# Re-timing of the block-transposed input path of the first layer (normalise, bias, store, reload, statistics) across the sync, Pool and Vector queues

A Trainium2 kernel in raw Bass, reviewed for correctness before it was run.

## The reference

~~~python
import numpy as np
import jax
import jax.numpy as jnp
def _softmax(x, axis=-1):
    return jax.nn.softmax(x, axis=axis)
def _gelu(x):
    return jax.nn.gelu(x, approximate=True)
def _silu(x):
    return jax.nn.silu(x)
def _sigmoid(x):
    return jax.nn.sigmoid(x)
def _layernorm(x, axis=-1, eps=1e-05):
    m = jnp.mean(x, axis=axis, keepdims=True)
    v = jnp.var(x, axis=axis, keepdims=True)
    return (x - m) / jnp.sqrt(v + eps)
def _scatter_add(tgt, idx, src, axis=0):
    return tgt.at[idx].add(src)
def _segment_sum(src, seg, n):
    return jax.ops.segment_sum(src, seg, n)
kernel_name = 'mk_cond_seq_d2_seqx_r4_d72e26'
def setup_inputs(seed: int=0):
    np.random.seed(seed)
    _w = jnp.asarray
    def _rec_inputs():
        import jax
        import jax.numpy as jnp
        _rk = jax.random.key(seed)
        x = 7.22e-05 + 1 * jax.random.normal(jax.random.fold_in(_rk, 1), (32, 256, 256), jnp.float32)
        _lenS = 256 - jax.random.randint(jax.random.fold_in(_rk, 7), (32,), 0, max(1, 256 // 4) + 1, jnp.int32)
        _lenS2 = 256 - jax.random.randint(jax.random.fold_in(_rk, 8), (32,), 0, max(1, 256 // 4) + 1, jnp.int32)
        cond_2048 = 0.00386106 + 1.00199 * jax.random.normal(jax.random.fold_in(_rk, 11), (32, 512), jnp.float32)
        _validS = jnp.arange(256)[None, :] < _lenS[:, None]
        _validS2 = jnp.arange(256)[None, :] < _lenS2[:, None]
        _causal = jnp.tril(jnp.ones((256, 256), dtype=bool))
        mask_BxS_ff1 = jnp.where(jnp.ones((32, 256), dtype=bool), 1.0, 0.0).astype(jnp.float32)
        mask_BxS_ik0 = jnp.where(jnp.broadcast_to(_validS[:, :], (32, 256)), 0, 1).astype(jnp.int32)
        return (x, cond_2048, mask_BxS_ff1, mask_BxS_ik0)
    x, cond_2048, mask_BxS_ff1, mask_BxS_ik0 = _rec_inputs()
    def _L0_cond_setup():
        import jax, jax.numpy as jnp
        import numpy as np
        B, T, D, H, TE = (8, 256, 256, 16, 512)
        LN_EPS = 1e-05
        def layer_norm(x, w, b):
            m = jnp.mean(x, axis=-1, keepdims=True)
            v = jnp.var(x, axis=-1, keepdims=True)
            return (x - m) / jnp.sqrt(v + LN_EPS) * w + b
        key = jax.random.key(seed)
        ks = jax.random.split(key, 8)
        s = lambda k, sh: jax.random.normal(k, sh, jnp.float32) * 0.02
        return dict(x=jax.random.normal(ks[0], (B, T, D), jnp.float32), emb=jax.random.normal(ks[1], (B, TE), jnp.float32), src_mask=jnp.ones((B, T), jnp.float32), norm_w=jnp.ones((D,), jnp.float32), norm_b=jnp.zeros((D,), jnp.float32), q_w=s(ks[2], (D, D)), q_b=jnp.zeros((D,), jnp.float32), k_w=s(ks[3], (D, D)), k_b=jnp.zeros((D,), jnp.float32), v_w=s(ks[4], (D, D)), v_b=jnp.zeros((D,), jnp.float32), emb_w=s(ks[5], (TE, 2 * D)), emb_b=jnp.zeros((2 * D,), jnp.float32), sb_norm_w=jnp.ones((D,), jnp.float32), sb_norm_b=jnp.zeros((D,), jnp.float32), out_w=s(ks[6], (D, D)), out_b=jnp.zeros((D,), jnp.float32))
    _L0_cond_all = _L0_cond_setup()
    _L0_cond_in = {k: v for k, v in _L0_cond_all.items() if k in ('norm_w', 'norm_b', 'q_w', 'q_b', 'k_w', 'k_b', 'v_w', 'v_b', 'emb_w', 'emb_b', 'sb_norm_w', 'sb_norm_b', 'out_w', 'out_b')}
    del _L0_cond_all
    def _L1_cond_setup():
        import jax, jax.numpy as jnp
        import numpy as np
        H = 16
        LN_EPS = 1e-05
        def _layernorm(x, scale, bias):
            mu = jnp.mean(x, axis=-1, keepdims=True)
            var = jnp.var(x, axis=-1, keepdims=True)
            return (x - mu) * jax.lax.rsqrt(var + LN_EPS) * scale + bias
        key = jax.random.key(seed)
        ks = jax.random.split(key, 8)
        B, T, D, E = (4, 1024, 256, 512)
        s = 0.02
        return {'x': jax.random.normal(ks[0], (B, T, D), jnp.float32), 'emb': jax.random.normal(ks[1], (B, E), jnp.float32), 'src_mask': jax.random.randint(ks[2], (B, T), 0, 2).astype(jnp.int32), 'norm_scale': jnp.ones((D,), jnp.float32), 'norm_bias': jnp.zeros((D,), jnp.float32), 'Wq': jax.random.normal(ks[3], (D, D), jnp.float32) * s, 'bq': jnp.zeros((D,), jnp.float32), 'Wk': jax.random.normal(ks[4], (D, D), jnp.float32) * s, 'bk': jnp.zeros((D,), jnp.float32), 'Wv': jax.random.normal(ks[5], (D, D), jnp.float32) * s, 'bv': jnp.zeros((D,), jnp.float32), 'film_emb_W': jax.random.normal(ks[6], (E, 2 * D), jnp.float32) * s, 'film_emb_b': jnp.zeros((2 * D,), jnp.float32), 'film_norm_scale': jnp.ones((D,), jnp.float32), 'film_norm_bias': jnp.zeros((D,), jnp.float32), 'film_out_W': jax.random.normal(ks[7], (D, D), jnp.float32) * s, 'film_out_b': jnp.zeros((D,), jnp.float32)}
    _L1_cond_all = _L1_cond_setup()
    _L1_cond_in = {k: v for k, v in _L1_cond_all.items() if k in ('norm_scale', 'norm_bias', 'Wq', 'bq', 'Wk', 'bk', 'Wv', 'bv', 'film_emb_W', 'film_emb_b', 'film_norm_scale', 'film_norm_bias', 'film_out_W', 'film_out_b')}
    del _L1_cond_all
    return {'x': x, 'cond_2048': cond_2048, 'mask_BxS_ff1': mask_BxS_ff1, 'mask_BxS_ik0': mask_BxS_ik0, 'L0_cond_norm_w': _L0_cond_in['norm_w'], 'L0_cond_norm_b': _L0_cond_in['norm_b'], 'L0_cond_q_w': _L0_cond_in['q_w'], 'L0_cond_q_b': _L0_cond_in['q_b'], 'L0_cond_k_w': _L0_cond_in['k_w'], 'L0_cond_k_b': _L0_cond_in['k_b'], 'L0_cond_v_w': _L0_cond_in['v_w'], 'L0_cond_v_b': _L0_cond_in['v_b'], 'L0_cond_emb_w': _L0_cond_in['emb_w'], 'L0_cond_emb_b': _L0_cond_in['emb_b'], 'L0_cond_sb_norm_w': _L0_cond_in['sb_norm_w'], 'L0_cond_sb_norm_b': _L0_cond_in['sb_norm_b'], 'L0_cond_out_w': _L0_cond_in['out_w'], 'L0_cond_out_b': _L0_cond_in['out_b'], 'L1_cond_norm_scale': _L1_cond_in['norm_scale'], 'L1_cond_norm_bias': _L1_cond_in['norm_bias'], 'L1_cond_Wq': _L1_cond_in['Wq'], 'L1_cond_bq': _L1_cond_in['bq'], 'L1_cond_Wk': _L1_cond_in['Wk'], 'L1_cond_bk': _L1_cond_in['bk'], 'L1_cond_Wv': _L1_cond_in['Wv'], 'L1_cond_bv': _L1_cond_in['bv'], 'L1_cond_film_emb_W': _L1_cond_in['film_emb_W'], 'L1_cond_film_emb_b': _L1_cond_in['film_emb_b'], 'L1_cond_film_norm_scale': _L1_cond_in['film_norm_scale'], 'L1_cond_film_norm_bias': _L1_cond_in['film_norm_bias'], 'L1_cond_film_out_W': _L1_cond_in['film_out_W'], 'L1_cond_film_out_b': _L1_cond_in['film_out_b']}
def reference(x, cond_2048, mask_BxS_ff1, mask_BxS_ik0, L0_cond_norm_w, L0_cond_norm_b, L0_cond_q_w, L0_cond_q_b, L0_cond_k_w, L0_cond_k_b, L0_cond_v_w, L0_cond_v_b, L0_cond_emb_w, L0_cond_emb_b, L0_cond_sb_norm_w, L0_cond_sb_norm_b, L0_cond_out_w, L0_cond_out_b, L1_cond_norm_scale, L1_cond_norm_bias, L1_cond_Wq, L1_cond_bq, L1_cond_Wk, L1_cond_bk, L1_cond_Wv, L1_cond_bv, L1_cond_film_emb_W, L1_cond_film_emb_b, L1_cond_film_norm_scale, L1_cond_film_norm_bias, L1_cond_film_out_W, L1_cond_film_out_b):
    import jax
    import jax.numpy as jnp
    def _L0_cond_ref(x, emb, src_mask, norm_w, norm_b, q_w, q_b, k_w, k_b, v_w, v_b, emb_w, emb_b, sb_norm_w, sb_norm_b, out_w, out_b):
        import jax, jax.numpy as jnp
        import numpy as np
        B, T, D, H, TE = (8, 256, 256, 16, 512)
        LN_EPS = 1e-05
        def layer_norm(x, w, b):
            m = jnp.mean(x, axis=-1, keepdims=True)
            v = jnp.var(x, axis=-1, keepdims=True)
            return (x - m) / jnp.sqrt(v + LN_EPS) * w + b
        Bx, Tx, Dx = x.shape
        xn = layer_norm(x, norm_w, norm_b)
        q = (xn @ q_w + q_b).reshape(Bx, Tx, H, -1)
        k = (xn @ k_w + k_b).reshape(Bx, Tx, H, -1)
        att = jnp.einsum('bnhl,bmhl->bnmh', q, k)
        mask = src_mask.reshape(Bx, 1, Tx, 1)
        att = att + (1.0 - mask) * -1000000.0
        att = jax.nn.softmax(att, axis=2)
        v = ((xn @ v_w + v_b) * src_mask[:, :, None]).reshape(Bx, Tx, H, -1)
        y = jnp.einsum('bnmh,bmhl->bnhl', att, v).reshape(Bx, Tx, Dx)
        e = jax.nn.silu(emb) @ emb_w + emb_b
        scale, shift = jnp.split(e[:, None, :], 2, axis=2)
        h = layer_norm(y, sb_norm_w, sb_norm_b) * (1.0 + scale) + shift
        h = jax.nn.silu(h) @ out_w + out_b
        return x + h
    def _L1_cond_ref(x, emb, src_mask, norm_scale, norm_bias, Wq, bq, Wk, bk, Wv, bv, film_emb_W, film_emb_b, film_norm_scale, film_norm_bias, film_out_W, film_out_b):
        import jax, jax.numpy as jnp
        import numpy as np
        H = 16
        LN_EPS = 1e-05
        def _layernorm(x, scale, bias):
            mu = jnp.mean(x, axis=-1, keepdims=True)
            var = jnp.var(x, axis=-1, keepdims=True)
            return (x - mu) * jax.lax.rsqrt(var + LN_EPS) * scale + bias
        B, T, D = x.shape
        dh = D // H
        xn = _layernorm(x, norm_scale, norm_bias)
        q = xn @ Wq + bq
        k = xn @ Wk + bk
        v = xn @ Wv + bv
        mask = (src_mask == 1)[:, :, None]
        k = jnp.where(mask, -jnp.inf, k)
        v = jnp.where(mask, 0.0, v)
        q = q.reshape(B, T, H, dh).transpose(0, 2, 1, 3)
        k = k.reshape(B, T, H, dh).transpose(0, 2, 1, 3)
        v = v.reshape(B, T, H, dh).transpose(0, 2, 1, 3)
        q = jax.nn.softmax(q, axis=-1)
        k = jax.nn.softmax(k, axis=2)
        attn = jnp.einsum('bhse,bhsd->bhed', k, v)
        y = jnp.einsum('bhtd,bhed->bhte', q, attn)
        y = y.transpose(0, 2, 1, 3).reshape(B, T, D)
        emb_out = jax.nn.silu(emb) @ film_emb_W + film_emb_b
        scale, shift = jnp.split(emb_out, 2, axis=-1)
        h = _layernorm(y, film_norm_scale, film_norm_bias) * (1.0 + scale[:, None, :]) + shift[:, None, :]
        h = jax.nn.silu(h) @ film_out_W + film_out_b
        return x + h
    x = _L0_cond_ref(x, cond_2048, mask_BxS_ff1, L0_cond_norm_w, L0_cond_norm_b, L0_cond_q_w, L0_cond_q_b, L0_cond_k_w, L0_cond_k_b, L0_cond_v_w, L0_cond_v_b, L0_cond_emb_w, L0_cond_emb_b, L0_cond_sb_norm_w, L0_cond_sb_norm_b, L0_cond_out_w, L0_cond_out_b)
    x = _L1_cond_ref(x, cond_2048, mask_BxS_ik0, L1_cond_norm_scale, L1_cond_norm_bias, L1_cond_Wq, L1_cond_bq, L1_cond_Wk, L1_cond_bk, L1_cond_Wv, L1_cond_bv, L1_cond_film_emb_W, L1_cond_film_emb_b, L1_cond_film_norm_scale, L1_cond_film_norm_bias, L1_cond_film_out_W, L1_cond_film_out_b)
    return x
_drawn_inputs = setup_inputs
def setup_inputs(seed=0):
    import zlib
    import numpy as np
    out = dict(_drawn_inputs(seed))
    spreads = {'L0_cond_norm_w': (1.0, 0.6),
     'L0_cond_norm_b': (0.0, 0.1),
     'L0_cond_q_b': (0.0, 0.8),
     'L0_cond_k_b': (0.0, 0.8),
     'L0_cond_v_b': (0.0, 0.1),
     'L0_cond_emb_b': (0.0, 0.1),
     'L0_cond_sb_norm_w': (1.0, 0.2),
     'L0_cond_sb_norm_b': (0.0, 0.301),
     'L0_cond_out_b': (0.0, 0.1),
     'L1_cond_norm_scale': (1.0, 0.2),
     'L1_cond_norm_bias': (0.0, 0.1),
     'L1_cond_bq': (0.0, 0.425),
     'L1_cond_bk': (0.0, 0.8),
     'L1_cond_bv': (0.0, 0.1),
     'L1_cond_film_emb_b': (0.0, 0.1),
     'L1_cond_film_norm_scale': (1.0, 0.2),
     'L1_cond_film_norm_bias': (0.0, 0.38),
     'L1_cond_film_out_b': (0.0, 0.1)}
    factors = {'L1_cond_Wk': 2.989}
    for name, (base, spread) in spreads.items():
        noise = np.random.default_rng([zlib.crc32(name.encode()), seed]).standard_normal(out[name].shape)
        drawn = base * np.exp(spread * noise) if base else spread * noise
        out[name] = jnp.asarray(drawn.astype(out[name].dtype))
    for name, factor in factors.items():
        out[name] = (out[name] * factor).astype(out[name].dtype)
    return out
~~~

## The kernel before

This version passed the check below.

Parts that the change does not touch are left out, as marked.

~~~python
from contextlib import ExitStack
import numpy as np
import concourse.bass as bass
from concourse import mybir
F32 = mybir.dt.float32
F32R = mybir.dt.float32r
I32 = mybir.dt.int32
ALU = mybir.AluOpType
ACT = mybir.ActivationFunctionType
AX = mybir.AxisListType
B = 32
T = 256
D = 256
H = 16
DH = 16
E = 512
EPS = 1e-5
NEG = -1.0e30
RING = 4
LAG_M = 13
LAG_S = 28
UNITS = "R0 R1 S0 S1 R2 S2 S3 R3 R4 S4 R5 S5 R6 R7 S6 S7".split()
LAST = (
# ... lines 24 to 26 left out
LOADS = (4, 2, 1, 5)
SHIFTS, MASKS = slice(3, 128, 32), slice(7, 128, 32)
TURNS = B + 5
ROUNDS = B + 6
EARLY = 2
RAMP = (2, 3)
BY_BLOCK = 6
BIASED = 4
BLOCKS = B - 5
# ... lines 36 to 42 left out
def places():
# ... lines 44 to 48 left out
    for kind, n, j in order:
# ... lines 50 to 52 left out
        if count["S"] == 0:
            b = 1 if count["R"] % 2 else 2
        elif kind == "S" and count["R"] == 8 * B:
            b = 0 if b == 1 else 1
        else:
# ... lines 58 to 61 left out
def kernel_body(nc, x, cond, mask_f, mask_i, weights, emb, cols, rows, ident_d, diag_d, fill, out):
    md = nc.dram_tensor("mask_parts", (B, 2, T), F32, kind="Internal").ap()
    xd = nc.dram_tensor("x_biased", (B, 128, 2 * D), F32, kind="Internal").ap()
    nd = nc.dram_tensor("key_mask", (B, T), F32, kind="Internal").ap()
    fd = nc.dram_tensor("y_second", (B, 128, 2 * D), F32, kind="Internal").ap()
    xnd = nc.dram_tensor("x_normed", (B, 128, 2 * D), F32, kind="Internal").ap()
    yd = nc.dram_tensor("y_normed", (B, 128, 2 * D), F32, kind="Internal").ap()
    with ExitStack() as ctx:
        def sb(name, shape, dt=F32, scope=ctx):
            return scope.enter_context(nc.sbuf_tensor("sb_" + name, shape, dt))
        def sem(name):
            return ctx.enter_context(nc.semaphore(name))
        psT = [ctx.enter_context(nc.psum_tensor(f"psT{i}", [128, 1024], F32)) for i in range(2)]
        psMM = ctx.enter_context(nc.psum_tensor("psM", [128, 1024], F32))
# ... lines 76 to 78 left out
        psY = ctx.enter_context(nc.psum_tensor("psY", [128, 512], F32))
        psX = ctx.enter_context(nc.psum_tensor("psX", [128, 512], F32))
# ... lines 81 to 117 left out
        FA = sb("FA", [128, 2, 2, B])
        FB = sb("FB", [128, 2, 2, B])
# ... lines 120 to 122 left out
        BD = sb("BD", [128, 4, 136])
# ... lines 124 to 132 left out
        with ExitStack() as first:
            EW = sb("EW", [128, 2, 4, 2 * D], scope=first)
        with ExitStack() as first:
            P = [sb(f"P{i}", [128, 1024], scope=first) for i in range(4)]
# ... lines 137 to 154 left out
        W = [[w[:, n, :, :] for n in range(3)] + [Wo[l][:, :, :]] for l, w in enumerate((W0, W1))]
# ... lines 156 to 173 left out
        R = [psT[0][:, 0:512], psT[0][:, 512:1024], psT[1][:, 0:512], psT[1][:, 512:1024],
# ... lines 175 to 229 left out
        def _(sp):
            def xload(n):
                sp.dma_start(xt[n % 2][:, :, :], x[n].rearrange("(k p) d -> p k d", p=128)).then_inc(s_x[n % 2], 16)
            def filled(i):
                for w, tile in enumerate((Qs[i], Ks[i])):
                    sp.dma_start(tile[3:128:4, :, :], ones[:, w:w + 1, :].to_broadcast([32, 8, T])).then_inc(p_fill, 16)
            xload(0)
            sp.dma_start(ident[:, :], ident_d).then_inc(s_ld[0], 16)
            sp.dma_start(mrow[:, :], mask_f).then_inc(s_ld[0], 16)
# ... lines 239 to 241 left out
            for n in range(2):
                sp.dma_start(W0[:, n, :, :], weights[:, 0, n]).then_inc(s_lw[n], 16)
            xload(1)
            sp.dma_start(W0[:, 2, :, :], weights[:, 0, 2]).then_inc(s_lw[2], 16)
            sp.dma_start(rb[:, 0, :], rows[0:1, :].to_broadcast([128, D])).then_inc(s_ld[1], 16)
# ... lines 247 to 264 left out
            def parts(n, w):
# ... lines 266 to 278 left out
                sp.dma_start(dst[1 + w:128:4, :, :], qp[w][:, 1, :, :]).then_inc(b, 16)
            def nstore(n):
                sp.wait_ge(s_xn, n + 1)
                sp.dma_start(xnd[n], xs[:, :, :, :, :].rearrange("p a i k c -> p (a i k c)")).then_inc(s_nd, 16)
            def nblocks(n):
                sp.wait_ge(s_nd, 16 * (n - BY_BLOCK + 1))
                if n > BY_BLOCK:
# ... lines 286 to 289 left out
                    sp.dma_start(tile[32 * q:32 * q + 32, :, :], by_block[q]).then_inc(s_nb, 16)
            def c_in(n):
                sp.wait_ge(s_cs, n + 1)
                sp.dma_start(Qs[n % RING][SHIFTS, :, :], ct[:, :]).then_inc(s_cin[n % 2], 16)
            def ystore(n):
                sp.wait_ge(s_y, n + 1)
                sp.dma_start(yd[n], Yn[n % 2][:, :, :, :, :].rearrange("p a i k c -> p (a i k c)")).then_inc(s_yo[n % 2], 16)
            def load(n):
                if n >= 5:
                    sp.wait_ge(e_x1, n - 4)
                if n < BIASED:
                    sp.dma_start(xr[n % 5], x[n].rearrange("(k p) d -> p k d", p=128)).then_inc(e_xr[n % 5], 16)
                else:
                    sp.wait_ge(s_xs, 16 * (n - BIASED + 1))
                    sp.dma_start(xr[n % 5], xd[n].rearrange("p (k d) -> p k d", k=2)).then_inc(e_xr[n % 5], 16)
            def xstore(n):
                sp.wait_ge(s_xb, n - BIASED + 1)
                sp.dma_start(xd[n], xo[:, :, :].rearrange("p k d -> p (k d)")).then_inc(s_xs, 16)
            def yload(n):
                sp.wait_ge(s_yo[n % 2], landed(n, 2))
                if n >= 3:
                    sp.wait_ge(e_f0, n - 2)
                by_block = yd[n].rearrange("(b s) (a e) -> a s b e", s=32, a=4)
                tile = y0[n % 3].rearrange("p k t -> p (k t)").rearrange("p (b e) -> p b e", b=4)
                for q in range(4):
                    sp.dma_start(tile[32 * q:32 * q + 32, :, :], by_block[q]).then_inc(e_y0[n % 3], 16)
            def key_mask(n):
                if n >= 2:
                    sp.wait_ge(e_mk, n - 1)
                sp.dma_start(kr[n % 2][:, 0, :], nd[n:n + 1, :].to_broadcast([128, T])).then_inc(e_kr[n % 2], 16)
            def fstore(n):
                sp.wait_ge(e_f1, n + 1)
                sp.dma_start(fd[n], y1s.rearrange("p a e -> p (a e)")).then_inc(e_fd, 16)
            def fload(n):
                sp.wait_ge(e_fd, 16 * n + 16)
                if n >= 2:
                    sp.wait_ge(e_u1, n - 1)
                by_block = fd[n].rearrange("(b s) (a e) -> a s b e", s=32, a=4)
                tile = y1T[n % 2].rearrange("p b i k s -> p b (i k s)")
                for q in range(4):
                    sp.dma_start(tile[32 * q:32 * q + 32, :, :], by_block[q]).then_inc(e_fl[n % 2], 16)
            def second(t):
                if ok(t + 2):
                    load(t + 2)
                    yload(t + 2)
                if ok(t - 1):
                    key_mask(t - 1)
                if 0 <= t - 4 < BLOCKS:
                    fstore(t - 4)
                    fload(t - 4)
                if t - 6 == B - 1:
                    for i in range(2):
                        sp.wait_ge(e_ob, B + i)
                        sp.dma_start(out[B - 1, 128 * i:128 * i + 128, :], x1[(B - 1) % 7][:, i, :])\
                            .then_inc(e_out[(B - 1) % 7], 16)
                elif ok(t - 6):
                    n = t - 6
                    sp.wait_ge(e_ob, n + 1)
                    sp.dma_start(out[n].rearrange("(k p) d -> p k d", p=128), x1[n % 7]).then_inc(e_out[n % 7], 16)
            for t in range(TURNS):
                if BIASED <= t + 1 < B:
                    xstore(t + 1)
                if ok(t + 2) and t < BY_BLOCK - 1:
                    sp.wait_ge(s_xn, t + 1)
                    xload(t + 2)
                if ok(t + 3) and t >= BY_BLOCK - 1:
                    sp.wait_ge(s_xn, t + 2)
                    xload(t + 3)
                if ok(t - 5):
                    ystore(t - 5)
                if t + 2 == BY_BLOCK:
                    sp.wait_ge(s_xn, t + 2)
                    xload(t + 3)
                if ok(t + 2) and t + 2 > BY_BLOCK:
                    nstore(t + 2)
                if t < RING:
                    sp.wait_ge(p_fill, 32 * t + 32)
                if ok(t):
                    parts(t, 0)
                if ok(t - 2):
                    c_in(t - 2)
                if ok(t):
                    parts(t, 1)
                if t + 2 == BY_BLOCK:
                    nstore(t + 2)
                if ok(t + 2) and t + 2 >= BY_BLOCK:
                    nblocks(t + 2)
                if t + 1 < RING:
                    filled(t + 1)
                if t == 0:
                    others()
                if t == 2:
                    sp.wait_ge(s_md, 32)
                if t == B:
                    for n in range(3):
                        load(n)
                        yload(n)
                if t == B + 1:
                    load(3)
                    yload(3)
                if t == B + 2:
                    sp.wait_ge(s_sT, 8 * (B - 2))
                    key_mask(0)
            for t in range(EARLY, ROUNDS):
                second(t)
            for i in range(7):
                n = B - 1 - (B - 1 - i) % 7
                sp.wait_ge(e_out[i], landed(n, 7) + (16 if n == B - 1 else 0))
        @block.gpsimd
        def _(g):
            g.memset(ph[:, :], -0.5).then_inc(p_pool, 1)
            g.wait_ge(p_pool, 1)
            g.memset(zero[:, :], 0.0).then_inc(p_pool, 1)
            def xnorm(n):
                g.wait_ge(s_st, 4 * n + 4)
                if n >= 1:
                    g.wait_ge(s_xn, n)
                k = slice(0, 2)
                g.tensor_scalar(ve[:, k], mv[:, k, 1], EPS, None, ALU.add).then_inc(s_rs, 1)
                g.wait_ge(s_rs, 3 * n + 1)
                g.tensor_tensor(rs[:, k], ve[:, k], ph[:, :], ALU.pow).then_inc(s_rs, 1)
                g.tensor_scalar(nm[:, k], mv[:, k, 0], -1.0, 0.0, ALU.mult, ALU.add).then_inc(s_rs, 1)
                if n == 1:
                    return
                g.wait_ge(s_rs, 3 * n + 3)
                if n > BY_BLOCK:
                    g.wait_ge(s_nd, 16 * (n - BY_BLOCK))
                elif 1 <= n < BY_BLOCK:
                    g.wait_ge(s_xtr, n)
                for k in range(2):
                    if n < BY_BLOCK:
                        ins = g.tensor_scalar(xn[:, k, :], xt[n % 2][:, k, :], nm[:, k:k + 1], rs[:, k:k + 1],
                                              ALU.add, ALU.mult)
                    else:
                        ins = g.tensor_scalar(xs[:, :, :, k, :].rearrange("p a i c -> p i a c"),
                                              xt[n % 2][:, k, :].rearrange("p (i a c) -> p i a c", i=2, a=4),
                                              nm[:, k:k + 1], rs[:, k:k + 1], ALU.add, ALU.mult)
                ins.then_inc(s_xn, 1)
            def xlow(n):
                g.wait_ge(s_xT, n + 1)
                g.wait_ge(s_vm, n)
                g.tensor_tensor(xT2[:, :, :].bitcast(F32R), xF[:, :, :], xT[:, :, :], ALU.subtract).then_inc(s_xl, 1)
            def ynorm(n):
                g.wait_ge(s_yd, 8 * n + 8)
                if n >= 1:
                    g.wait_ge(s_y, n)
                k = slice(2, 4)
                g.tensor_scalar(ve[:, k], mv[:, k, 1], EPS, None, ALU.add).then_inc(s_yr, 1)
# ... lines 438 to 474 left out
            g.wait_ge(p_pool, 2)
            xnorm(0)
            for i in range(RING):
                ins = g.memset(Vp[i][:, :, :, 16:17], 1.0)
            ins.then_inc(p_pool, 1)
            g.wait_ge(p_pool, 3)
            def xb_(n):
# ... lines 482 to 484 left out
                g.tensor_tensor(xr[n % 5], xr[n % 5], ob0, ALU.add).then_inc(e_xb, 1)
            def xbias(n):
                if n == BIASED:
                    g.wait_ge(s_ld[3], 16 * LOADS[3])
                else:
                    g.wait_ge(s_xs, 16 * (n - BIASED))
                g.wait_ge(s_x[n % 2], landed(n, 2))
                g.tensor_tensor(xo[:, :, :], xt[n % 2][:, :, :], ob0, ALU.add).then_inc(s_xb, 1)
            def hl0_(n):
# ... lines 494 to 496 left out
                g.tensor_tensor(hl[0][n % 2].bitcast(F32R), hb[0][n % 2], hh[0][n % 2], ALU.subtract).then_inc(e_hlp, 1)
            def for_later(t):
                i, part = divmod(t - 10, 2)
                if 0 <= i < 6 and part == 0:
                    g.wait_ge(s_ld[3], 16 * LOADS[3])
                    w = W[1][i // 2][:, i % 2, :]
                    g.tensor_scalar(w, w, col[:, 1, i % 2:i % 2 + 1], 1.0, ALU.mult, ALU.mult).then_inc(s_ws, 1)
                if 1 <= i < 7 and part:
                    i -= 1
                    g.wait_ge(s_wh, i + 1)
                    g.tensor_tensor(W1l[:, i // 2, i % 2, :].bitcast(F32R), W[1][i // 2][:, i % 2, :],
                                    W1h[:, i // 2, i % 2, :], ALU.subtract).then_inc(s_w1, 1)
                elif 24 <= t < 28:
                    l, k = divmod(t - 24, 2)
                    g.wait_ge(s_woh, l + 1)
# ... lines 512 to 518 left out
                g.tensor_scalar(ve[:, k], mv[:, k, 1], EPS, None, ALU.add).then_inc(e_rs[l], 1)
                g.wait_ge(e_rs[l], 4 * n + 1)
                g.tensor_tensor(rs[:, k], ve[:, k], ph[:, :], ALU.pow).then_inc(e_rs[l], 1)
                g.wait_ge(e_rs[l], 4 * n + 2)
                g.tensor_tensor(ve[:, k], mv[:, k, 0], rs[:, k], ALU.mult).then_inc(e_rs[l], 1)
                g.wait_ge(e_rs[l], 4 * n + 3)
                g.tensor_scalar(nm[:, k], ve[:, k], -1.0, None, ALU.mult).then_inc(e_rs[l], 1)
            def last_rs(i):
                n, k = B - 1, slice(2 + i, 3 + i)
                g.wait_ge(e_st1, 4 * n + 2 * i + 2)
                g.wait_ge(e_yn, n)
                g.tensor_scalar(ve[:, k], mv[:, k, 1], EPS, None, ALU.add).then_inc(e_rs1, 1)
                g.wait_ge(e_rs1, 4 * n + 2 * i + 1)
                g.tensor_tensor(rs[:, k], ve[:, k], ph[:, i:i + 1], ALU.pow).then_inc(e_rs1, 1)
            def xo_(n):
                g.wait_ge(e_xn, n + 1)
                g.tensor_tensor(x1[n % 7], x1[n % 7], ob1, ALU.add).then_inc(e_xo, 1)
            def kb_(n):
                g.wait_ge(e_mk, n + 1)
                if n >= 1:
                    g.wait_ge(e_ke, n)
                g.tensor_tensor(kb[:, 0, :], kx[:, :], bq[:, 4:6], ALU.add).then_inc(e_kb, 1)
                g.wait_ge(e_kb, 2 * n + 1)
                g.tensor_tensor(kb[:, 1, :], bq[:, 4:6], kb[:, 0, :], ALU.subtract).then_inc(e_kb, 1)
            def ken_(n):
                g.wait_ge(e_kd, n + 1)
                if n >= 1:
                    g.wait_ge(e_kt, n)
                for i in range(2):
                    ins = g.tensor_scalar(ken[:, i, :], ke[:, i, :], kd2[:, i:i + 1], 1.0, ALU.mult, ALU.mult)
                ins.then_inc(e_ken, 1)
            def hl_(n):
                g.wait_ge(e_hh1, n + 1)
                if n >= 2:
                    g.wait_ge(e_o1, n - 1)
                g.tensor_tensor(hl[1][n % 2].bitcast(F32R), hb[1][n % 2], hh[1][n % 2], ALU.subtract).then_inc(e_hl1, 1)
            def qs_(n):
                g.wait_ge(e_mq, n + 1)
                q4 = tq[n % 2].rearrange("p k (h d) -> p (k h) d", d=DH)
                g.tensor_tensor(q4, q4, qm[:, :].rearrange("p (h a) -> p h a", a=1).to_broadcast([128, 2 * H, DH]),
                                ALU.add).then_inc(e_qs, 1)
            def second(t):
                if ok(t - 1):
                    rs_(t - 1, 0, e_xn)
                if ok(t):
                    hl0_(t)
                if ok(t - 2):
                    kb_(t - 2)
                    qs_(t - 2)
                if ok(t - 1):
                    xo_(t - 1)
                if ok(t - 2):
                    ken_(t - 2)
                if ok(t - 5):
                    hl_(t - 5)
                if ok(t - 3):
                    rs_(t - 3, 1, e_yn)
            for t in range(B):
                if t >= BY_BLOCK:
                    xlow(t)
                if BIASED <= t + 1 < B:
                    xbias(t + 1)
                for_later(t)
                if ok(t - 5):
                    ynorm(t - 5)
                if ok(t - 2):
                    csplit(t - 2)
                if ok(t - 1):
                    vmask(t - 1)
                if t + 1 < BY_BLOCK:
                    xnorm(t + 1)
                elif ok(t + 2):
                    xnorm(t + 2)
                if ok(t):
                    split(t, 0)
                    split(t, 1)
                if t + 2 == BY_BLOCK:
                    xnorm(t + 2)
            ynorm(B - 5)
            csplit(B - 2)
            vmask(B - 1)
            csplit(B - 1)
            g.wait_ge(s_sT, 8 * (B - 3))
            xb_(0)
            ynorm(B - 4)
            rs_(0, 0, e_xn)
            xb_(1)
            ynorm(B - 3)
            rs_(1, 0, e_xn)
            ynorm(B - 2)
            xb_(2)
            ynorm(B - 1)
            rs_(2, 0, e_xn)
            xo_(0)
            freed(g)
            kb_(0)
            qs_(0)
            ken_(0)
            qs_(1)
            xb_(3)
            kb_(1)
            xo_(1)
            ken_(1)
            xo_(2)
            rs_(0, 1, e_yn)
            for t in range(4, B):
                second(t)
            kb_(B - 2)
            rs_(B - 1, 0, e_xn)
            ken_(B - 2)
            qs_(B - 2)
            hl_(B - 5)
            kb_(B - 1)
            rs_(B - 3, 1, e_yn)
            ken_(B - 1)
            qs_(B - 1)
            hl_(B - 4)
            rs_(B - 2, 1, e_yn)
            hl_(B - 3)
            last_rs(0)
            last_rs(1)
            hl_(B - 2)
            xo_(B - 1)
        @block.scalar
        def _(a):
            a.wait_ge(s_ld[0], 16 * LOADS[0])
            a.activation(ones[:, :, :].bitcast(F32R), fr[:, :, :], ACT.Identity)
            a.wait_ge(p_pe, 1)
            for k, dst in enumerate((mT, kT)):
                ins = a.activation(dst[:, :, :], psX[:, 2 * B * k:2 * B * k + 2 * B].rearrange("p (k b) -> p k b", k=2),
                                   ACT.Identity)
            ins.then_inc(p_act, 1)
            a.wait_ge(p_act, 1)
            def exponents(n, g):
                G = 8 * n + g
                a.wait_ge(s_sT, G + 1)
                if G >= 4:
# ... lines 656 to 690 left out
            def u_(n, l, src):
                if l == 1 and n < BLOCKS:
                    a.wait_ge(e_fl[n % 2], landed(n, 2, 4))
                else:
# ... lines 695 to 699 left out
                for d in range(2):
                    dst, blocks = ub[l][n % 2][:, d, :], src[:, d, :]
                    if l == 1 and n < BLOCKS:
                        dst = dst.rearrange("p (k b s) -> p b k s", k=2, b=4)
                        blocks = y1T[n % 2][:, :, d, :, :]
# ... lines 705 to 818 left out
            def gathered():
# ... lines 820 to 826 left out
                ins.then_inc(p_act, 1)
            def for_later(t):
                i, part = divmod(t - 11, 2)
                if 0 <= i < 6 and part == 0:
                    a.wait_ge(s_ws, i + 1)
                    a.activation(W1h[:, i // 2, i % 2, :].bitcast(F32R), W[1][i // 2][:, i % 2, :], ACT.Identity)\
                        .then_inc(s_wh, 1)
                elif t in (12, 14):
                    l = t // 2 - 6
                    a.activation(Woh[l][:, :, :].bitcast(F32R), Wo[l][:, :, :], ACT.Identity).then_inc(s_woh, 1)
            for t in range(B):
                if ok(t):
                    xturned(t)
                for_later(t)
                if t == 0:
                    biases(0)
# ... lines 843 to 972 left out
        def _(v):
            def stats(n, k):
                if k == 0:
                    v.wait_ge(s_x[n % 2], landed(n, 2))
# ... lines 977 to 981 left out
            v.memset(psY[:, T:2 * T], 0.0).then_inc(p_zero, 1)
            stats(0, 0)
            stats(0, 1)
            v.wait_ge(s_ld[0], 16 * LOADS[0])
            v.tensor_scalar(mr3[:, :], irow[:, :], 1, None, ALU.is_equal).then_inc(p_mneg, 1)
# ... lines 987 to 1010 left out
            def film(m):
                if m < 2:
                    v.wait_ge(p_act, 7)
                    for d in range(2):
                        v.tensor_scalar(sc[:, m, d, :], ev[:, m, d, :], col[:, m, 8 + d:9 + d], 1.0, ALU.add, ALU.add)\
                            .then_inc(p_film, 1)
                elif m < 6:
                    l, d = divmod(m - 2, 2)
                    v.wait_ge(p_film, 6)
                    v.tensor_scalar(FA[:, l, d, :], sc[:, l, d, :], col[:, l, 12 + d:13 + d], 0.5, ALU.mult, ALU.mult)\
                        .then_inc(p_film, 1)
                    v.scalar_tensor_tensor(FB[:, l, d, :], sc[:, l, d, :], col[:, l, 14 + d:15 + d], ev[:, l, 2 + d, :],
                                           ALU.mult, ALU.add).then_inc(p_film, 1)
                elif m < 8:
                    v.wait_ge(p_film, 14)
                    for d in range(2):
# ... lines 1027 to 1033 left out
            def reduce(n, j):
                v.wait_ge(s_sm, 8 * n + j + 1)
                if n >= 2 and j == 0:
                    v.wait_ge(s_cx, 2 * n - 2)
                scores = pairs[place["R", n, j][0]][:, :].rearrange("p (k t) -> p k t", k=4)
                v.tensor_reduce(cm[n % 2][:, 4 * j:4 * j + 4], scores, AX.X, ALU.max, negate=True).then_inc(s_mx, 1)
            def xlow(n):
# ... lines 1041 to 1043 left out
                v.tensor_tensor(xT2[:, :, :].bitcast(F32R), psX[:, :].rearrange("p (k t) -> p k t", k=2),
                                xT[:, :, :], ALU.subtract).then_inc(s_xl, 1)
            def xturn(n):
                v.wait_ge(s_nb, 64 * (n - BY_BLOCK + 1))
                if n > BY_BLOCK:
# ... lines 1049 to 1094 left out
            def x1_(n):
                v.wait_ge(e_o0, n + 1)
                if n < BIASED:
                    v.wait_ge(e_xb, n + 1)
                else:
# ... lines 1100 to 1121 left out
            def xl_(n):
                v.wait_ge(e_xT, n + 1)
                if n == 0:
                    v.wait_ge(s_xs, 16 * (B - BIASED))
                if n >= 2:
                    v.wait_ge(e_k, n - 1)
# ... lines 1128 to 1228 left out
                    st1_(t - 4)
                if ok(t - 1):
                    x1_(t - 1)
                    st0_(t - 1)
                if ok(t - 2):
                    dk_(t - 2)
                if ok(t):
                    h_(t, 0)
                if ok(t - 5):
                    h_(t - 5, 1)
                if 0 <= t - 4 < BLOCKS:
                    ynt_(t - 4)
                if ok(t - 2):
                    dq_(t - 2)
                    mq_(t - 2)
                if ok(t - 3):
                    bd_(t - 3)
                if ok(t - 6):
                    ob_(t - 6)
                if ok(t - 2):
                    kd_(t - 2)
                if ok(t + 1):
                    yt_(t + 1)
                if ok(t - 3):
                    yd_(t - 3)
                if ok(t - 1):
                    xl_(t - 1)
            def maxima(t, i):
                n, j = stage(t, i, LAG_M)
                if ok(n):
                    reduce(n, j)
            def first_turn():
                first_weight(1)
                stats(1, 0)
                stats(1, 1)
                v.wait_ge(s_rs, 6)
                v.wait_ge(s_xtr, 1)
                for k in range(2):
                    ins = v.tensor_scalar(xn[:, k, :], xt[1][:, k, :], mv[:, k, 0:1], rs[:, k:k + 1],
                                          ALU.subtract, ALU.mult)
                ins.then_inc(s_xn, 1)
                first_weight(2)
                v.wait_ge(p_pe, 4)
                v.tensor_tensor(rb[:, 0, :], rb[:, 0, :], psY[:, 0:256], ALU.add).then_inc(p_vb, 1)
            def swish():
                v.tensor_reduce(sum4[:, :], ident[:, :].rearrange("p (j b) -> p b j", j=4), AX.X, ALU.add)\
                    .then_inc(p_sum, 1)
                v.wait_ge(p_act, 4)
                v.scalar_tensor_tensor(cT[:, :, :], tc[:, :, :], 1.0, psY[:, 0:4 * B].rearrange("p (k b) -> p k b", k=4),
                                       ALU.add, ALU.mult).then_inc(p_film, 1)
                v.wait_ge(p_film, 1)
                v.tensor_scalar(cT[:, :, :], cT[:, :, :], 0.5, None, ALU.mult).then_inc(p_film, 1)
            for t in range(B):
                if t == 3:
                    v.wait_ge(p_pe, 8)
                    v.tensor_tensor(rb[:, 2, :], rb[:, 2, :], psT[0][:, 512:768], ALU.add).then_inc(p_ve, 1)
                maxima(t, 0)
                if t in RAMP:
                    xlow(t)
                maxima(t, 1)
                if t < BY_BLOCK and t not in RAMP:
                    xlow(t)
                if t == 0:
                    first_turn()
                maxima(t, 2)
                if 1 <= t < BY_BLOCK - 1:
                    stats(t + 1, 0)
                elif t >= BY_BLOCK - 1 and ok(t + 2):
                    stats(t + 2, 0)
                if ok(t - 5):
                    ystats(t - 5, 1)
                if t == 1:
                    swish()
                maxima(t, 3)
                if 4 <= t < 14:
                    film(t - 4)
                maxima(t, 4)
                if 1 <= t < BY_BLOCK - 1:
                    stats(t + 1, 1)
                elif t >= BY_BLOCK - 1 and ok(t + 2):
                    stats(t + 2, 1)
                maxima(t, 5)
                if t + 1 >= BY_BLOCK and ok(t + 1):
                    xturn(t + 1)
                maxima(t, 6)
                if ok(t - 4):
                    divide(t - 4, 0)
                maxima(t, 7)
                if ok(t - 4):
                    ystats(t - 4, 0)
                if t >= BY_BLOCK:
                    divide(t - 4, 1)
                if ok(t):
                    vbias(t)
                if ok(t - 4) and t < BY_BLOCK:
                    divide(t - 4, 1)
                if t + 2 == BY_BLOCK:
                    stats(t + 2, 0)
                    stats(t + 2, 1)
            reduce(B - 2, 3)
            reduce(B - 2, 4)
            reduce(B - 2, 5)
            ystats(B - 5, 1)
            reduce(B - 2, 6)
            reduce(B - 2, 7)
            reduce(B - 1, 0)
            reduce(B - 1, 1)
            divide(B - 4, 0)
            reduce(B - 1, 2)
            ystats(B - 4, 0)
            reduce(B - 1, 3)
            reduce(B - 1, 4)
            reduce(B - 1, 5)
            divide(B - 4, 1)
            reduce(B - 1, 6)
            reduce(B - 1, 7)
            ystats(B - 4, 1)
            yt_(0)
            yt_(1)
            divide(B - 3, 0)
            v.wait_ge(s_sT, 8 * (B - 3))
            h_(0, 0)
            yt_(2)
            hl_(0)
            h_(1, 0)
            yt_(3)
            x1_(0)
            st0_(0)
            hl_(1)
            ystats(B - 3, 0)
            divide(B - 3, 1)
            ystats(B - 3, 1)
            x1_(1)
            st0_(1)
            h_(2, 0)
            divide(B - 2, 0)
            ystats(B - 2, 0)
            divide(B - 2, 1)
            ystats(B - 2, 1)
            xl_(0)
            hl_(2)
            divide(B - 1, 0)
            ystats(B - 1, 0)
            divide(B - 1, 1)
            ystats(B - 1, 1)
            x1_(2)
            st0_(2)
            freed(v)
            dq_(0)
            xl_(1)
            dk_(0)
            mq_(0)
            dq_(1)
            kd_(0)
            mq_(1)
            h_(3, 0)
            dk_(1)
            xl_(2)
            bd_(0)
            hl_(3)
# ... lines 1389 to 1433 left out
        def _(pe):
# ... lines 1435 to 1523 left out
            def values(n, gr, free=False):
# ... lines 1525 to 1527 left out
                if free:
                    pass
                elif gr == 0 and n >= 1:
                    pe.wait_ge(s_yd, 8 * n - 2)
                elif gr == 0:
                    pe.wait_ge(s_cs, 2)
                elif gr == 2:
                    pe.wait_ge(s_ye, 2 * n + 1)
                for m in range(2):
# ... lines 1537 to 1542 left out
            def cturn(n, free=False):
                pe.wait_ge(s_cx, 2 * n + 2)
                if free:
                    pass
                elif n >= 2:
                    pe.wait_ge(s_ye, 2 * n - 2)
                elif n >= 1:
                    pe.wait_ge(s_cs, n)
                pe.transpose(psY[0:64, 0:128], cx[:, :, :, :].rearrange("p o c k -> p (o c k)"), ident[:, :])\
                    .then_inc(s_ct, 1)
            def yturn(n, k, free=False):
                if free or not ok(n + 2):
                    pe.wait_ge(s_ye, 2 * n + 2)
                if free:
                    pass
                elif k == 1:
                    pe.wait_ge(s_yd, 8 * n + 2)
                elif ok(n + 2):
                    pe.wait_ge(s_cs, n + 3)
                for q in range(4):
                    ins = pe.transpose(psY[:, 128 * q:128 * q + 128], yT[n % 2][:, q, 128 * k:128 * k + 128],
                                       ident[:, :])
                ins.then_inc(s_yt, 1)
            def xturn(n):
                pe.wait_ge(s_xn, n + 1)
                if n == 2:
                    pe.wait_ge(s_qf, 4)
                elif n >= 3:
                    pe.wait_ge(s_vb, n)
                for d in range(2):
# ... lines 1573 to 1576 left out
            def qk(n, w):
                if w == 0:
                    pe.wait_ge(s_xl, n + 1)
                    if n >= BY_BLOCK:
                        pe.wait_ge(s_vb, n)
                elif n >= 2:
                    pe.wait_ge(s_qf, 2 * n + 1)
                if n == 0:
# ... lines 1585 to 1597 left out
            def o0_(n):
# ... lines 1599 to 1606 left out
                if n - 4 >= BLOCKS:
                    pe.wait_ge(e_u1, n - 3)
                elif n >= 1:
                    pe.wait_ge(e_x1, n)
                natural(r_o0, 0, n).then_inc(e_o0, 1)
            def k_(n):
# ... lines 1613 to 1616 left out
                if n >= 2:
                    pe.wait_ge(e_bd, n - 1)
                elif n >= 1:
                    pe.wait_ge(e_mk, n)
                for o in range(2):
                    ins = product(r_k[:, o, :], (W1h[:, 1, :, :], W1l[:, 1, :, :]), (xT1[n % 2], xTl[n % 2]), o=o)
                ins.then_inc(e_k, 1)
            def qv_(n):
                pe.wait_ge(e_xl, n + 1)
                if n >= 2:
                    pe.wait_ge(e_yd, 2 * (n - 1))
                elif n >= 1:
                    pe.wait_ge(e_dq, n)
                    pe.wait_ge(e_vk, n)
# ... lines 1631 to 1660 left out
            def last_o1():
# ... lines 1662 to 1665 left out
                for i in range(2):
                    for d in range(2):
                        for m, w in enumerate((Wol, Woh)):
                            pe.matmul(r_last[i], hi[:, d, 128 * i:128 * i + 128].bitcast(F32R),
                                      w[1][:, d, :].bitcast(F32R), start=(d == 0 and m == 0), stop=False)
                pe.wait_ge(e_hlast, 2)
                for i in range(2):
# ... lines 1673 to 1744 left out
            def embeddings(step):
                if step == 0:
# ... lines 1747 to 1750 left out
                    embed(0).then_inc(p_pe, 1)
                elif step == 1:
                    pe.wait_ge(s_vb, 2)
                    embed(1).then_inc(p_pe, 1)
                elif step == 2:
                    pe.wait_ge(s_ld[3], 16 * LOADS[3])
                    pe.wait_ge(p_act, 5)
                    pe.wait_ge(p_sum, 1)
                    gather(0)
                    column(psT[0][:, 256:258], 1, 1)
                elif step == 3:
                    pe.wait_ge(p_act, 6)
                    gather(1)
# ... lines 1764 to 1767 left out
            for t in range(B):
# ... lines 1769 to 1771 left out
                if t < BY_BLOCK:
                    xturn(t)
                if t == 2:
                    embeddings(1)
# ... lines 1776 to 1804 left out
                if ok(t - 2):
                    cturn(t - 2)
                if ok(t) and t not in RAMP:
                    qk(t, 1)
                if t == 0:
# ... lines 1810 to 1980 left out
def kernel(**inputs):
# ... lines 1982 to 1989 left out
    for name, a in (given | packed(inputs)).items():
        a = np.ascontiguousarray(a)
        arrays[f"in_{name}"] = a
        args.append(nc.dram_tensor(f"in_{name}", a.shape, mybir.dt.from_np(a.dtype), kind="ExternalInput").ap())
    args.append(nc.dram_tensor("out_0", (B, T, D), F32, kind="ExternalOutput").ap())
# ... lines 1995 to 1998 left out
~~~

## The change

The change moves the input pipeline for batches from BY_BLOCK on further ahead of its consumers. Pool normalises batch t+2 at the start of a turn and biases it later. The sync queue then stores the normalised batch, reloads it by blocks, stores the biased batch and fetches batch t+4. Vector takes statistics three batches ahead and transposes the next batch early in the turn. Turns 4 and 5 carry the extra calls that bridge the old lead and the new one.

~~~diff
--- before.py
+++ after.py
@@ -346,22 +346,29 @@
                     n = t - 6
                     sp.wait_ge(e_ob, n + 1)
                     sp.dma_start(out[n].rearrange("(k p) d -> p k d", p=128), x1[n % 7]).then_inc(e_out[n % 7], 16)
             for t in range(TURNS):
-                if BIASED <= t + 1 < B:
+                if BIASED <= t + 1 <= BY_BLOCK:
                     xstore(t + 1)
-                if ok(t + 2) and t < BY_BLOCK - 1:
+                if t < BY_BLOCK - 1:
                     sp.wait_ge(s_xn, t + 1)
                     xload(t + 2)
-                if ok(t + 3) and t >= BY_BLOCK - 1:
+                if t == BY_BLOCK - 1:
                     sp.wait_ge(s_xn, t + 2)
                     xload(t + 3)
+                if t >= BY_BLOCK and ok(t + 2):
+                    nstore(t + 2)
                 if ok(t - 5):
                     ystore(t - 5)
+                if t >= BY_BLOCK and ok(t + 2):
+                    nblocks(t + 2)
+                    xstore(t + 2)
+                if t >= BY_BLOCK and ok(t + 4):
+                    xload(t + 4)
                 if t + 2 == BY_BLOCK:
                     sp.wait_ge(s_xn, t + 2)
                     xload(t + 3)
-                if ok(t + 2) and t + 2 > BY_BLOCK:
+                if t + 1 == BY_BLOCK:
                     nstore(t + 2)
                 if t < RING:
                     sp.wait_ge(p_fill, 32 * t + 32)
                 if ok(t):
@@ -371,10 +378,13 @@
                 if ok(t):
                     parts(t, 1)
                 if t + 2 == BY_BLOCK:
                     nstore(t + 2)
-                if ok(t + 2) and t + 2 >= BY_BLOCK:
+                if BY_BLOCK - 2 <= t < BY_BLOCK:
                     nblocks(t + 2)
+                if t + 1 == BY_BLOCK:
+                    xstore(t + 2)
+                    xload(t + 4)
                 if t + 1 < RING:
                     filled(t + 1)
                 if t == 0:
                     others()
@@ -575,24 +585,30 @@
                     rs_(t - 3, 1, e_yn)
             for t in range(B):
                 if t >= BY_BLOCK:
                     xlow(t)
-                if BIASED <= t + 1 < B:
+                if t >= BY_BLOCK and ok(t + 2):
+                    xnorm(t + 2)
+                if BIASED <= t + 1 <= BY_BLOCK:
                     xbias(t + 1)
-                for_later(t)
                 if ok(t - 5):
                     ynorm(t - 5)
                 if ok(t - 2):
                     csplit(t - 2)
                 if ok(t - 1):
                     vmask(t - 1)
                 if t + 1 < BY_BLOCK:
                     xnorm(t + 1)
+                elif t + 1 == BY_BLOCK:
+                    xnorm(t + 2)
                 elif ok(t + 2):
-                    xnorm(t + 2)
+                    xbias(t + 2)
+                for_later(t)
                 if ok(t):
                     split(t, 0)
                     split(t, 1)
+                if t + 1 == BY_BLOCK:
+                    xbias(t + 2)
                 if t + 2 == BY_BLOCK:
                     xnorm(t + 2)
             ynorm(B - 5)
             csplit(B - 2)
@@ -1285,31 +1301,37 @@
                 maxima(t, 0)
                 if t in RAMP:
                     xlow(t)
                 maxima(t, 1)
+                if t > BY_BLOCK and ok(t + 1):
+                    xturn(t + 1)
                 if t < BY_BLOCK and t not in RAMP:
                     xlow(t)
                 if t == 0:
                     first_turn()
                 maxima(t, 2)
                 if 1 <= t < BY_BLOCK - 1:
                     stats(t + 1, 0)
-                elif t >= BY_BLOCK - 1 and ok(t + 2):
+                elif t == BY_BLOCK - 1:
                     stats(t + 2, 0)
                 if ok(t - 5):
                     ystats(t - 5, 1)
                 if t == 1:
                     swish()
                 maxima(t, 3)
+                if t >= BY_BLOCK and ok(t + 3):
+                    stats(t + 3, 0)
                 if 4 <= t < 14:
                     film(t - 4)
                 maxima(t, 4)
                 if 1 <= t < BY_BLOCK - 1:
                     stats(t + 1, 1)
-                elif t >= BY_BLOCK - 1 and ok(t + 2):
+                elif t == BY_BLOCK - 1:
                     stats(t + 2, 1)
+                elif ok(t + 3):
+                    stats(t + 3, 1)
                 maxima(t, 5)
-                if t + 1 >= BY_BLOCK and ok(t + 1):
+                if BY_BLOCK - 1 <= t <= BY_BLOCK:
                     xturn(t + 1)
                 maxima(t, 6)
                 if ok(t - 4):
                     divide(t - 4, 0)
@@ -1324,8 +1346,11 @@
                     divide(t - 4, 1)
                 if t + 2 == BY_BLOCK:
                     stats(t + 2, 0)
                     stats(t + 2, 1)
+                if t + 1 == BY_BLOCK:
+                    stats(t + 3, 0)
+                    stats(t + 3, 1)
             reduce(B - 2, 3)
             reduce(B - 2, 4)
             reduce(B - 2, 5)
             ystats(B - 5, 1)
~~~

## The check

The check is the build for the chip, then a run in the instruction-level simulator with its race detector on. The run must end, and the outputs must be finite and agree with the reference within bounds. The ways it can end:

A. it passes
B. a data race: two accesses to the same memory (SBUF, PSUM or DRAM) that nothing orders, a PSUM bank conflict among them
C. a semaphore race: a wait that different increments can meet, or an increment or clear that is not ordered with a wait and can change what the wait sees
D. deadlock or hang: instructions wait on each other for ever, whether the build finds the cycle, the simulator stops, or the run times out
E. NaN or inf turns up in an output or on the way
F. wrong values: finite, but they differ from the reference by more than the check allows
G. a read of memory that was never written or still holds another tile's data, or an access out of bounds
H. the build refuses the kernel: no space, an operand or instruction that the hardware rules do not allow, or a check of the builder such as low-precision accumulation
I. the chip stops the program with an error

## The review, before the run

**Least trusted place: the Vector turn loop, second half of the statistics.** The first half is guarded: `if t >= BY_BLOCK and ok(t + 3): stats(t + 3, 0)`. The second half hangs on a chain:

`if 1 <= t < BY_BLOCK - 1:` / `elif t == BY_BLOCK - 1:` / `elif ok(t + 3): stats(t + 3, 1)`.

The last arm no longer has a lower bound on t. At t = 0 the first test fails because 1 <= 0 is false. The second fails because 0 is not 5. With `ok` meaning a valid batch number, ok(3) holds, so Vector issues `stats(3, 1)` in turn 0. The old arm, `elif t >= BY_BLOCK - 1 and ok(t + 2)`, excluded this turn.

**Counts on `s_st`.** `g.wait_ge(s_st, 4 * n + 4)` fixes four increments per batch, so two per half.
- `stats(0, 0)` and `stats(0, 1)` bring it to 4.
- `first_turn()` runs both halves of batch 1 and brings it to 8.
- `stats(3, 1)` comes next, since `maxima` is still empty under `LAG_M = 13`.
- The body is partly hidden. Two increments per half suggest a statistics instruction, a wait on it, then the aggregate. That wait would be 4·3 + 2·1 + 1 = 15, while the count stands at 9.

The visible increments of `s_st` come from Vector alone, and the missing ones (batch 2 and `stats(3, 0)`) lie behind this wait in its own queue. Vector then stops for ever. Pool stops at `xnorm(2)`, which wants 12, at the latest, and the other engines follow. A hidden wait on the previous batch's `s_rs` or `s_xn` in this half would also be unsatisfiable, since batch 2 has no statistics yet.

**A companion race.** For k = 1 there is no `s_x` wait, so the stray half can read `xt[1][:, 1, :]` at once. Sync in turn 1 does `sp.wait_ge(s_xn, 2)` and then `xload(3)` into `xt[1]`. That second `s_xn` increment comes from `first_turn()`, before the stray read. Nothing orders the read with the load. If sync gets through `parts(0, 0)` and `parts(0, 1)`, the detector could name this pair before the standstill is found. That needs the read to precede every blocking wait in the hidden lines.

**The rest of the schedule, checked apart from that.**
- Loads: 0 and 1 up front, 2–6 in turns 0–4, 7 in turn 4, 8 and 9 in turn 5, then t+4 up to 31. Each is issued once.
- `xt` reuse: from turn 6, `xload(t + 4)` follows `nstore(t + 2)`, which waits `s_xn >= t + 3`. It also follows `xstore(t + 2)`, which waits for `xbias(t + 2)`. Both of Pool's readers of that parity are finished, and so are the statistics, since `xnorm(n)` first waits for `s_st` at `4 * n + 4`. Loads 7, 8 and 9 are covered likewise by `s_xn` and by xstore 5, 6 and 7.
- `xnorm` on Pool: 1–5, then 6 at the end of turn 4, 7 in turn 5, then t+2. In order and complete.
- `xbias` and `xstore`: 4, 5, 6, 7, then t+2 on both queues. `xo` is protected by `s_xs`.
- `xs`: `xnorm(n)` waits `s_nd >= 16 * (n - BY_BLOCK)`, so the previous store has landed.
- `nstore` and `nblocks`: 6 and 7 in turns 4 and 5, then t+2. Each `nblocks` follows its store.
- `xturn`: 6 and 7 after `maxima(t, 5)`, then t+1 after `maxima(t, 1)`. Its blocks were issued one sync turn before.
- `nblocks(8)` ahead of `parts(6, 0)`: it probably needs `xturn(7)`, whose preceding `maxima(6, 5)` is batch 5, slot 0. That needs parts 5 rather than 6, so there is no cycle.
- Intended statistics: 2–5, 6, 7, 8 at the end of turn 5, then 9–31. Complete. Batch 3's second half is the one issued twice, in turns 0 and 2.

Shapes, dtypes and arithmetic are unchanged. The defect is in the instruction stream and does not depend on data.

Chances: A 0.02, B 0.33, C 0.02, D 0.60, E 0.01, F 0.01, G 0.01, H 0.00, I 0.00.

Forecast: D.

## The result

The version failed with a data race.

~~~text
RaceCondition: Single-core race (core 0)
WRITE(sb_xt1) without proper synchronization with prior op READ(sb_xt1) which is DVE instruction #33, but this WRITE is only synchronized with DVE instructions through #27. The current op is SDMA packets on HWDGE queue of SP (qSPDynamicHW) engines 0,1,2,3,4,5,6,7,8,9,10,11,12,13,14,15 (#34 on engine 0).
Prior Instruction I-7122 : DVE BNStats out=[dt.float32@sb_st_set+6:[[24, 128], [1, 6]]] in=[dt.float32@sb_xt1_set+256:[[512, 128], [1, 256]]]  update:S[s_st]++1
Current Instruction I-99 :  SP DMACopy wait:S[s_xn]>=2 out=[dt.float32@sb_xt1_set:[[512, 128], [256, 2], [1, 256]]] in=[dt.float32@in_x_set+196608:[[256, 128], [32768, 2], [1, 256]]] queue=qSPDynamicHW mode=Copy oob_is_err=True cce_op=AluOpType.bypass single_packet=False ant_dge_precooked=True  update:S[s_x1]+=16
~~~

## The repair

A later version passed the same check. Against the failing version:

~~~diff
--- before.py
+++ after.py
@@ -1321,19 +1321,19 @@
                 if t >= BY_BLOCK and ok(t + 3):
                     stats(t + 3, 0)
                 if 4 <= t < 14:
                     film(t - 4)
                 maxima(t, 4)
                 if 1 <= t < BY_BLOCK - 1:
                     stats(t + 1, 1)
                 elif t == BY_BLOCK - 1:
                     stats(t + 2, 1)
-                elif ok(t + 3):
+                elif t >= BY_BLOCK and ok(t + 3):
                     stats(t + 3, 1)
                 maxima(t, 5)
                 if BY_BLOCK - 1 <= t <= BY_BLOCK:
                     xturn(t + 1)
                 maxima(t, 6)
                 if ok(t - 4):
                     divide(t - 4, 0)
                 maxima(t, 7)
                 if ok(t - 4):
~~~

## Why

**The fault.** The statistics block of Vector's turn loop now ends in an arm with no lower bound on t:

`elif ok(t + 3):`
`stats(t + 3, 1)`

BY_BLOCK is 6. At t = 0, `if 1 <= t < BY_BLOCK - 1:` is false, and so is `elif t == BY_BLOCK - 1:`. The last arm is reached with batch number 3, which is valid, so Vector issues `stats(3, 1)` in turn 0. Turns 1 to 4 take the first arm and turn 5 the second. From turn 6 the last arm does what was meant, so turn 0 is the only stray trip. The old arm, `elif t >= BY_BLOCK - 1 and ok(t + 2):`, excluded it.

**How the message comes about.**
- The read is a BNStats on `sb_xt1_set+256`, 256 elements wide, writing `sb_st_set+6` and raising `s_st`. That is the k = 1 half of an odd batch.
- The write reads from `in_x_set+196608`. One batch is 256 × 256 = 65536 elements, and 3 × 65536 = 196608, so it loads x[3]. With its `wait:S[s_xn]>=2` it is `xload(t + 2)` of sync's turn 1, after `sp.wait_ge(s_xn, t + 1)`.
- The second `s_xn` increment is `ins.then_inc(s_xn, 1)` in `first_turn()`. In Vector's queue `first_turn()` comes before the stray call. The wait therefore covers Vector only up to that increment, and the message says "only synchronized with DVE instructions through #27" while the read is #33.

No other call fits. `stats(1, 1)` sits in `first_turn()` ahead of the increment and is ordered. The proper `stats(3, 1)` of turn 2 follows `stats(3, 0)`, whose `v.wait_ge(s_x[n % 2], landed(n, 2))` holds it until the load has landed. Only the k = 0 half has that wait. The stray half runs alone, so it neither waits for x[3] nor is waited for by the load. In the run its read came before the load, while the buffer still held batch 1.

**The repair.** The one changed line is `elif t >= BY_BLOCK and ok(t + 3):`. At t = 0 no arm is taken and the stray read is no longer issued. This cures the cause rather than silencing the check, because the surplus instruction is gone. Batch 3 keeps both halves in turn 2, as before the change. The diff holds nothing else, and the version with it passed, so the rest of the rescheduling stands as written.

**What is not settled.** The run stopped at the race, so what the stray call would have done later is not shown. It adds at least one surplus `s_st` increment. Each batch has four, and Pool waits with `g.wait_ge(s_st, 4 * n + 4)`. Depending on lines of `stats` that are left out, Vector could stop for ever on a wait inside the half, or Pool could pass its waits early. Both are not run.

## On a chip

The chip would have nothing to order the DMA into `xt[1]` with the Vector read either; the Trainium skill's page "Trainium Architecture — The Big Picture" calls unsynchronised access to the same memory a real hazard. The stray statistics alone might be overwritten when batches 2 and 3 are measured in turns 1 and 2, so the graver harm by the code is what the half does through `s_st`: a wait inside it could stall the queues, or its surplus count could release Pool early. No chip run is shown.

## The review in hindsight

The review found the cause exactly: the arm without a lower bound, `stats(3, 1)` in turn 0, and the very pair the tool reported, with `xload(3)` behind the `s_xn` increment of `first_turn()`. It gave that race 0.33 and chose D at 0.60.

The step that went wrong is the ranking: the review let "Vector then stops for ever" decide the outcome and treated the race as a side case. Whether Vector would have stopped is not shown; the claim rested on a wait of 15 inside lines that are left out. Even if that wait exists, a standstill that the build does not find shows in the simulator when no queue can run further, while the race was reported at the load.

The visible code leaned towards the load being reached. In turn 1 sync needs only `s_xn` at 2, already raised before the stray call. On Pool, `split(0, 0)` and `split(0, 1)` stand ahead of `xnorm(2)`, the place where the review had Pool stop at the latest. What `parts` itself waits on is left out, so this was likely and not certain.

## What to carry to other kernels

When a schedule is shifted, evaluate every arm of an if/elif chain at the first trips. An arm that loses its lower bound also catches the trips that the earlier arms skip. Where a stage is split into halves and only the first half waits for its input, a lone second half may have nothing that orders it with the load of its buffer. When one stray instruction could both race and hang, ask which the run meets first: here the race was reported at the conflicting access, while a hang that the build does not find shows in the simulator when no queue can run further.
